# A change to a kernel

A Trainium2 kernel in raw Bass. Each change is traced through the code before it is run; then its result is given, and at the end why.

## The inputs

From the reference program:

~~~python
kernel_name = 'mk_gnn_resnorm_d2_gnn_r8_09f1d0'
~~~

The reference program's inputs, by name, type and shape:

~~~text
x: float32 [12500, 128]
src: int32 [200000]
dst: int32 [200000]
edge_type_8: int32 [200000]
L0_gnn_node_proj_w: float32 [128, 128]
L0_gnn_node_proj_b: float32 [128]
L0_gnn_edge_W: float32 [2, 8, 128, 128]
L0_gnn_edge_b: float32 [2, 8, 128]
L0_gnn_gru_wih: float32 [2, 384, 128]
L0_gnn_gru_whh: float32 [2, 384, 128]
L0_gnn_gru_bih: float32 [2, 384]
L0_gnn_gru_bhh: float32 [2, 384]
L0_gnn_out_w: float32 [128, 128]
L0_gnn_out_b: float32 [128]
L1_gnn_W1: float32 [128, 128]
L1_gnn_R1: float32 [128, 128]
L1_gnn_W2: float32 [128, 128]
L1_gnn_R2: float32 [128, 128]
L1_gnn_W3: float32 [128, 128]
L1_gnn_Wh: float32 [128, 128]
L1_gnn_bh: float32 [128]
~~~

## The kernel

This version passes the check below. Parts that the changes do not touch are left out, as marked.

~~~python
# ... lines 1 to 3 stand in the diff
from concourse.alu_op_type import AluOpType as ALU
F32 = mybir.dt.float32
I32 = mybir.dt.int32
BF16 = mybir.dt.bfloat16
ACT = mybir.ActivationFunctionType
AX_X = mybir.AxisListType.X
P = 128
GROUP = 4
WINDOW_LOG2 = 7
# ... lines 13 to 18 stand in the diff
EPS = 1e-5
def gnn_kernel(nc, x, src, dst, edge_type, proj_w, proj_b, edge_w, gru_wih, gru_whh, gru_bih,
               gru_bhh, out_w, out_b, w1, r1, w2, r2, w3, wh, bh, out):
    nodes, feat = x.shape
    edges = src.shape[0]
# ... lines 24 to 27 left out
    full_chunks = nodes // CHUNK
    tail_nodes = nodes - full_chunks * CHUNK
    assert full_chunks % 2 == 0 and 0 < tail_nodes
    chunks = full_chunks + 1
    tail_tiles = -(-tail_nodes // P)
    turns = -(-edges // (P * SLOTS))
    turns += turns % 2
    edge_tiles = turns * SLOTS
    groups = edge_tiles // GROUP
    blocks = -(-edge_tiles // P)
    full_rows = edges // P
    rest_edges = edges - full_rows * P
    used_tiles = full_rows + (rest_edges > 0)
    last_groups = max(1, -(-(used_tiles - (turns - 1) * SLOTS) // GROUP))
# ... lines 42 to 47 stand in the diff
    gathered += [conv_tables[0], conv_tables[1], conv_tables[0]]
    state_dram = nc.dram_tensor("state_dram", (P, nodes), F32, kind="Internal").ap()
    x1_dram = nc.dram_tensor("x1_dram", (nodes, feat), F32, kind="Internal").ap()
    with ExitStack() as ctx:
        def sb(name, shape, dt=F32):
            return ctx.enter_context(nc.sbuf_tensor(name, shape, dt))
        def sem(name):
            return ctx.enter_context(nc.semaphore(name))
        sums = sb("sums", [P, 2, sums_width])
        idx = sb("idx", [P, edge_tiles], I32)
        offset = sb("offset", [P, edge_tiles])
# ... lines 59 to 70 stand in the diff
        window_iota = sb("window_iota", [P, WINDOW])
        proj_wt = sb("proj_wt", [P, P])
        edge_wt = sb("edge_wt", [P, layers, types * P])
        gru_wt = sb("gru_wt", [P, layers, 2, gates * P])
        out_wt = sb("out_wt", [P, P])
        conv_w = sb("conv_w", [P, 6, P])
# ... lines 77 to 83 stand in the diff
        rstd = sb("rstd", [P, TILES])
        rows = sb("rows", [P, SLOTS, feat])
        onehot = sb("onehot", [P, 2, GROUP, WINDOW])
# ... lines 87 to 89 left out
        node_in = nodes_region[:, 0:2 * CHUNK].rearrange("p (u j d) -> p u j d", u=2, d=P)
        left = nodes_region[:, 2 * CHUNK:4 * CHUNK].rearrange("p (u n) -> p u n", u=2)
        tmp = nodes_region[:, 4 * CHUNK:8 * CHUNK].rearrange("p (u n) -> p u n", u=4)
        wide = nodes_region[:, 8 * CHUNK:8 * CHUNK + WIDE * types * P].rearrange("p (u n) -> p u n", u=WIDE)
        state_in = sb("state_in", [P, 2, CHUNK])
        state_out = sb("state_out", [P, 2, CHUNK])
# ... lines 96 to 104 left out
        def row_part(words):
            nonlocal at_row
            at_row += words
            assert at_row <= 2 * sums_width
            return sums_flat[0:1, at_row - words:at_row]
        ext_row = row_part(2 * stage_words).rearrange("p (k n) -> p k n", k=2)
        group_row = row_part(2 * groups).rearrange("p (k n) -> p k n", k=2)
        turn_row = row_part(turns)
# ... lines 113 to 120 stand in the diff
        weights_in = sem("weights_in")
        bias_in = sem("bias_in")
        raw_in = sem("raw_in")
# ... lines 124 to 133 left out
        group_step = sem("group_step")
        base_kept = sem("base_kept")
        base_spread = sem("base_spread")
# ... lines 137 to 154 left out
        def width(c):
            return tail_nodes if isinstance(c, int) and c == full_chunks else CHUNK
        def tiles_of(c):
            n = width(c)
# ... lines 159 to 178 stand in the diff
                eng.wait_ge(semaphore, (c - depth) * per + per)
        def move_rows(eng, c, table, buf, load, semaphore):
            if width(c) == CHUNK:
                d = table[bass.ds(c * CHUNK, CHUNK), :].rearrange("(j p) d -> p j d", p=P)
                eng.dma_start(buf if load else d, d if load else buf).then_inc(semaphore, 16)
                return
            for j, at, n in tiles_of(c):
                d = table[c * CHUNK + at:c * CHUNK + at + n, :]
                buf_j = buf[0:n, j, :]
                eng.dma_start(buf_j if load else d, d if load else buf_j).then_inc(semaphore, 16)
# ... lines 189 to 205 left out
        def setup_sync(sp):
            sp.wait_ge(staged_zero, 3)
            for k, a in enumerate((dst, src, edge_type)):
# ... lines 209 to 213 left out
                if rest_edges:
                    sp.dma_start(stage_int[last_full:last_full + 1, k, last, 0:rest_edges],
                                 a[full_rows * P:edges].rearrange("(p e) -> p e", p=1)).then_inc(edges_in, 16)
            for k, n, block_in in raw_loads:
                sp.dma_start(raw_w[:, k:k + n, :] if n > 1 else raw_w[:, k, :], block_in).then_inc(raw_in, 16)
            sp.dma_start(proj_bias[:, :], proj_b.rearrange("(p a) -> p a", a=1)).then_inc(bias_in, 16)
            for k, w in enumerate(conv_ws):
                sp.dma_start(conv_w[:, k, :], w).then_inc(weights_in, 16)
            for layer in range(layers):
                for k, b in enumerate((gru_bih, gru_bhh)):
# ... lines 224 to 231 stand in the diff
            for k, value in enumerate((nodes, 0, 0)):
                pool.memset(stage_int[:, k, last, :], value).then_inc(staged_zero, 1)
            pool.iota(chunk_end_row, [[CHUNK, chunks]], base=CHUNK, channel_multiplier=0,
                      allow_small_or_imprecise_dtypes=True)
# ... lines 236 to 241 stand in the diff
            pool.memset(ident[:, :], 0.0).then_inc(ident_zero, 1)
            pool.wait_ge(ident_zero, 1)
            pool.affine_select(out=ident[:, :], in_=ident[:, :], compare_op=ALU.not_equal, fill=1.0, base=0,
# ... lines 245 to 249 left out
        def setup_vector(dve):
# ... lines 251 to 283 left out
            dve.wait_ge(group_step, 7)
            dve.tensor_single_scalar(plan_cell[0:1, 3:4], plan_cell[0:1, 2:3], WINDOW_LOG2,
                                     ALU.logical_shift_right).then_inc(group_step, 1)
            dve.wait_ge(group_step, 8)
            dve.tensor_scalar(plan_cell[0:1, 0:1], plan_cell[0:1, 3:4], 1.0, None, ALU.add).then_inc(group_step, 1)
            shape = [1, chunks, turns]
            dve.tensor_tensor(before_row, turn_row.rearrange("p (c i) -> p c i", c=1).broadcast_to(shape),
                              chunk_end_row.rearrange("p (c i) -> p c i", i=1).broadcast_to(shape),
                              ALU.is_lt).then_inc(group_step, 1)
            dve.memset(end_row[:, 0:1], 0.0)
            dve.wait_ge(group_step, 10)
            dve.tensor_reduce(end_row[:, 1:chunks + 1], before_row, AX_X, ALU.add).then_inc(group_step, 1)
# ... lines 296 to 314 stand in the diff
            dve.wait_ge(base_spread, 1)
            dve.wait_ge(turn_out, 2 * blocks)
            by_group = offset[:, :].rearrange("p (g t) -> p g t", t=GROUP)
            dve.tensor_tensor(by_group, by_group,
                              bank[:, 0, 0:groups].rearrange("p (g a) -> p g a", a=1).broadcast_to([P, groups, GROUP]),
                              ALU.subtract).then_inc(group_step, 1)
        def setup_tensor(pe):
            pe.wait_ge(const_ready, 3)
            pe.wait_ge(raw_in, 16 * len(raw_loads))
            for k in range(n_raw):
                pe.transpose(raw_bank(k), raw_w[:, k, :], ident[:, :]).then_inc(raw_turned, 1)
# ... lines 326 to 389 left out
        def edge_pool(pool, number, rounds):
            def hand(i, v):
                pool.tensor_copy(idx_ring[:, v, :], idx[:, bass.ds(i * SLOTS, 2 * SLOTS)]).then_inc(idx_ready, 1)
            def take_pair(r, n, v):
                i = n * 2
                for u in range(2):
                    turn = pool.snap((rounds * number + r) * turns + i + u)
                    for g, _ in turn_groups(i + u):
# ... lines 398 to 402 left out
                        for k in range(g * GROUP, (g + 1) * GROUP):
                            at = u * SLOTS + k
# ... lines 405 to 407 left out
            looped = (turns // 2 - 1) // 2
# ... lines 409 to 416 left out
        def edge_rounds(engine, eng, number, rounds):
# ... lines 418 to 425 left out
            elif engine == "vector":
                first_windows(eng)
                with eng.Fori(0, rounds) as r:
# ... lines 429 to 433 left out
                    eng.wait_ge(onehot_ready, (rounds * number + r) * (turns * TURN_GROUPS) + turns * TURN_GROUPS)
                    eng.tensor_scalar(window_iota[:, :], window_iota[:, :], float(WINDOW), None, ALU.add)
                    eng.tensor_scalar(window_row, window_row, float(WINDOW), float(nodes), ALU.add,
# ... lines 437 to 455 stand in the diff
            return {name: sem(f"{tag}_{name}") for name in names}
        def type_bank(j, half, pairs):
            return (6 if pairs == 1 or j % 2 else 4) + half
        def type_rows_tensor(pe, ph, layer, pairs):
            def stage(c, q):
                pe.wait_ge(ph["left_ready"], c + 1)
                for j, at, n in tiles_of(c):
                    for h, copied in enumerate((ph["type_out_0"], ph["type_out_1"])):
                        if j >= pairs or not isinstance(c, int) or c >= 1:
                            pe.wait_ge(copied, c * TILES + (j - pairs + 1))
                        pe.matmul(bank[0:n, type_bank(j, h, pairs), :], left[:, q, at:at + n], edge_wt[:, layer, h * CHUNK:(h + 1) * CHUNK],
                                  start=True, stop=True).then_inc(ph["type_made"], 1)
            return stage
        def type_rows_copy(act, ph, pairs):
            def stage(c, q):
                for j, at, n in tiles_of(c):
                    if not isinstance(c, int) or c >= 1:
                        act.wait_ge(ph["type_stored"][j], c * 16)
                    for half, out_sem in enumerate((ph["type_out_0"], ph["type_out_1"])):
                        act.wait_ge(ph["type_made"], (c * TILES + j) * 2 + half + 1)
                        act.copy(wide[0:n, j, half * CHUNK:(half + 1) * CHUNK],
                                 bank[0:n, type_bank(j, half, pairs), :]).then_inc(out_sem, 1)
            return stage
        def type_rows_store(sp, ph, table):
            def stage(c, q):
                for j, at, n in tiles_of(c):
                    gate(sp, (ph["type_out_0"], c * TILES + j + 1), (ph["type_out_1"], c * TILES + j + 1))
                    sp.dma_start(table[bass.ds(c * CHUNK + at, n), :],
                                 wide[0:n, j, :]).then_inc(ph["type_stored"][j], 16)
# ... lines 485 to 490 left out
        def pair_sems(ph, tag, names, parts=2):
# ... lines 492 to 496 left out
        def wait_chunk(eng, ph, c, q):
            eng.wait_ge(ph["x_in"][q], 16 * moves(c, q) if isinstance(c, int) else (c - q) * 8 + 16)
        def buffer_stored(eng, semaphores, c, q):
            if not isinstance(c, int) or c >= 2:
                eng.wait_ge(semaphores[q], (c - q) * 8)
        def store_state(sp, ph, ready, buf):
            def stage(c, q):
                gate(sp, (ph[ready], c + 1))
                sp.dma_start(state_dram[:, cols(c)], buf[:, q, 0:width(c)]).then_inc(ph["state_stored"][q], 16)
            return stage
        def load_state(sp, ph, used):
            def stage(c, q):
                if not isinstance(c, int) or c >= 2:
                    gate(sp, (ph[used], c - 1))
                sp.dma_start(state_in[:, q, 0:width(c)], state_dram[:, cols(c)]).then_inc(ph["state_loaded"][q], 16)
# ... lines 512 to 521 left out
        def project_phase(engine, eng):
            ph = project
            if engine == "sync":
                def load(c, q):
                    if not isinstance(c, int) or c >= 2:
                        gate(eng, (ph["x_turned"], c - 1))
                    move_rows(eng, c, x, node_in[:, q], True, ph["x_in"][q])
                def end():
                    type_rows_end(eng, ph)
                    state_stores_end(eng, ph)
                return [(load, 0), (store_state(eng, ph, "left_ready", left), 2),
                        (type_rows_store(eng, ph, type_tables[0]), 3)], end
            if engine == "tensor":
                def turn(c, q):
                    wait_chunk(eng, ph, c, q)
                    reuse(eng, ph["xt_ready"], c)
                    for j, at, n in tiles_of(c):
                        mm = eng.transpose(bank[:, 2, at:at + n], node_in[0:n, q, j, :], ident[0:n, 0:n])
# ... lines 540 to 546 left out
                def end():
                    eng.wait_ge(base_kept, 1)
                    eng.matmul(bank[:, 0, 0:groups], ones[0:1, :], base_float[:, :], start=True,
                               stop=True).then_inc(base_spread, 1)
# ... lines 551 to 553 left out
            if engine == "scalar":
                def keep(c, q):
# ... lines 556 to 558 left out
                    eng.copy(tmp[:, q, 0:n], bank[:, 2, 0:n]).then_inc(ph["xt_ready"], 1)
                def relu(c, q):
                    n = width(c)
                    eng.wait_ge(ph["projected"], c + 1)
                    left_free(eng, ph, c, q)
                    eng.activation(left[:, q, 0:n], bank[:, 3, 0:n], ACT.Relu,
                                   bias=proj_bias[:, 0:1]).then_inc(ph["left_ready"], 1)
                return [(keep, 0), (relu, 1), (type_rows_copy(eng, ph, 2), 2)], nothing
            def end():
                eng.wait_ge(group_step, 19)
                eng.memset(sums[:, 0, :], 0.0)
                eng.memset(sums[:, 1, :], 1.0)
            return [], end
        def gru_tensor(pe, ph, layer):
# ... lines 573 to 578 stand in the diff
                    for k, (side, g) in enumerate(terms):
                        moving = state_in[:, q, 0:n] if side else sums[:, 0, cols(c)]
                        mm = pe.matmul(bank[:, b, 0:n], gru_wt[:, layer, side, g * P:(g + 1) * P], moving,
                                       start=(k == 0), stop=(k == len(terms) - 1))
                mm.then_inc(ph["gates_made"], 1)
            return stage
        def gru_scalar_gates(act, ph, layer):
            def stage(c, q):
                n = width(c)
                act.wait_ge(ph["gates_made"], c + 1)
                reuse(act, ph["blended"], c)
                for g in range(2):
                    act.activation(tmp[:, g, 0:n], bank[:, 2 + g, 0:n], ACT.Sigmoid,
                                   bias=rz_bias[:, layer, g:g + 1]).then_inc(ph["rz_ready"], 1)
            return stage
        def gru_vector_candidate(dve, ph, layer):
            def stage(c, q):
                n = width(c)
                dve.wait_ge(ph["rz_ready"], c * 2 + 1)
                reuse(dve, ph["blended"], c)
                dve.scalar_tensor_tensor(out=tmp[:, 2, 0:n], in0=bank[:, 5, 0:n],
                                         scalar=gate_bias[:, layer, 1, 2:3], in1=tmp[:, 0, 0:n],
                                         op0=ALU.add, op1=ALU.mult).then_inc(ph["cand_step"], 1)
                dve.wait_ge(ph["rz_ready"], c * 2 + 2)
                dve.wait_ge(ph["cand_step"], c + 1)
                dve.tensor_tensor(tmp[:, 2, 0:n], tmp[:, 2, 0:n], bank[:, 4, 0:n], ALU.add).then_inc(ph["gates_free"], 1)
            return stage
        def gru_scalar_tanh(act, ph, layer):
            def stage(c, q):
                n = width(c)
                act.wait_ge(ph["gates_free"], c + 1)
                act.activation(tmp[:, 3, 0:n], tmp[:, 2, 0:n], ACT.Tanh,
                               bias=gate_bias[:, layer, 0, 2:3]).then_inc(ph["cand_ready"], 1)
            return stage
        def gru_vector_blend(dve, ph, wait_left):
            def stage(c, q):
# ... lines 615 to 620 left out
                dve.tensor_tensor(tmp[:, 2, 0:n], tmp[:, 2, 0:n], tmp[:, 1, 0:n], ALU.mult).then_inc(ph["blend_step"], 1)
                dve.wait_ge(ph["blend_step"], c * 3 + 2)
                dve.tensor_tensor(tmp[:, 2, 0:n], tmp[:, 2, 0:n], tmp[:, 3, 0:n], ALU.add).then_inc(ph["blend_step"], 1)
                dve.wait_ge(ph["blend_step"], c * 3 + 3)
                dve.tensor_scalar(left[:, q, 0:n], tmp[:, 2, 0:n], 0.0, None, ALU.max).then_inc(ph["blended"], 1)
            return stage
        def gru_phase(tag, names):
            ph = phase_sems(tag, ["gates_made", "gates_free", "rz_ready", "cand_step", "cand_ready", "blend_step",
# ... lines 629 to 635 stand in the diff
            if engine == "sync":
                def end():
                    type_rows_end(eng, ph)
                    state_stores_end(eng, ph)
# ... lines 640 to 662 stand in the diff
                for j, at, m in tiles_of(c):
                    mm = pe.matmul(bank[0:m, 6, j * P:(j + 1) * P], buf(q)[:, at:at + m], conv_w[:, w, :],
# ... lines 665 to 684 stand in the diff
                gate(sp, (ph["table_out"], c + 1))
                move_rows(sp, c, table, wide[:, q, 0:CHUNK].rearrange("p (j d) -> p j d", d=P), False,
                          ph["table_stored"][q])
            return stage
# ... lines 689 to 703 stand in the diff
                    op = dve.bn_stats(stat[0:m, j, :], node_in[0:m, q, j, :])
                op.then_inc(ph["norm_step"], 1)
# ... lines 706 to 708 left out
                op.then_inc(ph["norm_step"], 1)
                dve.wait_ge(ph["rstd_ready"], c * 2 + 1)
                for m, j0, j1 in spans:
                    op = dve.reciprocal(rstd[0:m, j0:j1], rstd[0:m, j0:j1])
                op.then_inc(ph["rstd_ready"], 1)
                dve.wait_ge(ph["rstd_ready"], c * 2 + 2)
# ... lines 715 to 717 left out
                op.then_inc(ph["normed"], 1)
            return stage
# ... lines 720 to 726 stand in the diff
        def normed_store(sp, ph, table):
            def stage(c, q):
                gate(sp, (ph["normed"], c + 1))
                move_rows(sp, c, table, node_in[:, q], False, ph["normed_stored"][q])
            return stage
# ... lines 732 to 759 stand in the diff
                def end():
                    stores_end(eng, ph["normed_stored"])
                    stores_end(eng, ph["table_stored"])
                    state_stores_end(eng, ph)
                return [(load_state(eng, ph, "blended"), 0), (load_again(eng, ph, x), 0),
                        (normed_store(eng, ph, x1_dram), 1), (store_state(eng, ph, "kept", state_out), 1),
                        (conv_rows_store(eng, ph, conv_tables[0]), 2)], end
            if engine == "tensor":
# ... lines 768 to 815 stand in the diff
            ph, root, nxt = convs[k], 2 * k + 1, 2 * k + 2
            keeps = k == 0
            if engine == "sync":
                def end():
# ... lines 820 to 831 stand in the diff
                return [(root_term, 0), (conv_rows_tensor(eng, ph, nxt, lambda q: left[:, q]), 1)], nothing
# ... lines 833 to 861 stand in the diff
            if engine == "sync":
# ... lines 863 to 878 stand in the diff
        def following(engine, eng):
            for number, phase in enumerate(phases):
                stages, end = phase(engine, eng)
                if engine == "vector":
                    first_windows(eng)
                    eng.wait_ge(windows_set, number + 1)
                if engine in ("tensor", "vector"):
                    stages = [(edge_stage(engine, eng, number), 0)] + stages
# ... lines 887 to 893 left out
        def apart(engine, eng):
            rounds = eng.snap(eng.value_load(plan_cell[0:1, 0:1], min_val=1, max_val=nodes // WINDOW + 2))
            for number, phase in enumerate(phases):
                edge_rounds(engine, eng, number, rounds)
                barrier(eng, engine)
                stages, end = phase(engine, eng)
# ... lines 900 to 904 left out
        def passes(engine, eng):
            stages, end = project_phase(engine, eng)
# ... lines 907 to 965 left out
~~~

## The check

Each version is built for the chip and then run in the instruction-level simulator with its race detector on. The run must end, and the outputs must be finite and agree with the reference within bounds. A version can fail by a data race, a semaphore race, a deadlock, NaN or inf, wrong values, a read of memory that it has not written, or a refusal by the build. The simulator fills memory that was never written with NaN and refuses most reads of bytes that still belong to an earlier tile.

## Change 1, to the kernel above

~~~diff
--- before.py
+++ after.py
@@ -1,3 +1,4 @@
+import math
 from contextlib import ExitStack
 import concourse.bass as bass
 from concourse import mybir
@@ -13,6 +14,7 @@
 WINDOW = 1 << WINDOW_LOG2
 SLOTS = 24
 TURN_GROUPS = SLOTS // GROUP
+SPREAD = 8
 CHUNK = 512
 TILES = CHUNK // P
 WIDE = TILES
@@ -42,6 +44,12 @@
     left_out = TURN_GROUPS - last_groups
     sums_width = nodes + WINDOW
     assert groups <= 512
+    def turns_below(n):
+        if n >= nodes:
+            return turns
+        tile = (edges / P) * math.sqrt(n / nodes) + SPREAD
+        return min(turns, int(tile) // SLOTS + 1)
+    turn_end = [0] + [turns_below((c + 1) * CHUNK) for c in range(chunks)]
     type_tables = [nc.dram_tensor(f"type_table{u}", (nodes, types * feat), F32, kind="Internal").ap() for u in range(2)]
     conv_tables = [nc.dram_tensor(f"conv_table{u}", (nodes, feat), F32, kind="Internal").ap() for u in range(2)]
     gathered = [t.rearrange("n (t d) -> (n t) d", t=types) for t in type_tables]
@@ -59,12 +67,10 @@
         group_rows = sb("group_rows", [P, groups], I32)
         base_row = group_rows[0:1, :]
         window_row = group_rows[32:33, :]
-        turn_ends = group_rows[64:65, 0:chunks + 1]
         plan_cell = sb("plan_cell", [1, 4], I32)
         ident = sb("ident", [P, P])
         ones = sb("ones", [P, P])
         ones_bf16 = sb("ones_bf16", [P, P], BF16)
-        base_float = sb("base_float", [1, groups])
         zero = sb("zero", [P, 1])
         eps = sb("eps", [P, 1])
         window_iota0 = sb("window_iota0", [P, WINDOW])
@@ -77,7 +83,13 @@
         proj_bias = sb("proj_bias", [P, 1])
         gate_bias = sb("gate_bias", [P, layers, 2, gates])
         rz_bias = sb("rz_bias", [P, layers, 2])
-        bias_rows = sb("bias_rows", [1, 2, P])
+        out_bias = sb("out_bias", [1, P])
+        head_bias = sb("head_bias", [P, P])
+        node_tiles = (chunks - 1) * TILES + tail_tiles
+        deg = sb("deg", [P, node_tiles])
+        inv_deg = sb("inv_deg", [P, node_tiles])
+        sqrt_deg = sb("sqrt_deg", [P, node_tiles])
+        dinv = sb("dinv", [P, node_tiles])
         idx_ring = sb("idx_ring", [P, 2, 2 * SLOTS], I32)
         stat = sb("stat", [P, TILES, 6])
         moments = sb("moments", [P, TILES, 2])
@@ -113,8 +125,10 @@
         before_row = row_part(chunks * turns).rearrange("p (c i) -> p c i", c=chunks)
         chunk_end_row = row_part(chunks)
         end_row = row_part(chunks + 1)
-        check_row = row_part(chunks + turns)
+        check_row = row_part(chunks + turns + 1)
+        limit_row = row_part(chunks)
         plan_row = row_part(8)
+        base_float = row_part(groups)
         bank = ctx.enter_context(nc.psum_tensor("bank", [P, 8, 512], F32))
         staged_zero = sem("staged_zero")
         edges_in = sem("edges_in")
@@ -159,20 +173,17 @@
             return [(j, j * P, min(P, n - j * P)) for j in range(-(-n // P))]
         def cols(c):
             return bass.ds(c * CHUNK, width(c))
+        def per_row(values, c, m, j0, j1):
+            return values[0:m, bass.ds(c * TILES + j0, j1 - j0)].rearrange("p (j a) -> p j a", a=1).broadcast_to(
+                [m, j1 - j0, P])
+        def spans_of(c):
+            return [(P, 0, TILES)] if width(c) == CHUNK else [(m, j, j + 1) for j, _, m in tiles_of(c)]
+        def by_tile(buf, m, j0, j1):
+            return buf[0:m, j0 * P:j1 * P].rearrange("p (j d) -> p j d", d=P)
         def sweep(eng, stages):
-            most = max(lag for _, lag in stages)
-            first = most + 2 + most % 2
-            for s in range(first):
+            for s in range(chunks + max(lag for _, lag in stages)):
                 for stage, lag in stages:
-                    if s - lag >= 0:
-                        stage(s - lag, (s - lag) % 2)
-            with eng.Fori(first // 2, full_chunks // 2) as pair:
-                for u in range(2):
-                    for stage, lag in stages:
-                        stage(pair * 2 + (u - lag), (u - lag) % 2)
-            for s in range(full_chunks, chunks + most):
-                for stage, lag in stages:
-                    if s - lag < chunks:
+                    if 0 <= s - lag < chunks:
                         stage(s - lag, (s - lag) % 2)
         def reuse(eng, semaphore, c, depth=1, per=1):
             if not isinstance(c, int) or c >= depth:
@@ -224,8 +235,8 @@
                     for g in range(gates):
                         sp.dma_start(gate_bias[:, layer, k, g:g + 1],
                                      b[layer, g * P:(g + 1) * P].rearrange("(p a) -> p a", a=1)).then_inc(weights_in, 16)
-            for k, b in enumerate((out_b, bh)):
-                sp.dma_start(bias_rows[0:1, k, :], b.rearrange("(a n) -> a n", a=1)).then_inc(weights_in, 16)
+            sp.dma_start(out_bias[:, :], out_b.rearrange("(a n) -> a n", a=1)).then_inc(weights_in, 16)
+            sp.dma_start(head_bias[:, :], bh.rearrange("(a n) -> a n", a=1).broadcast_to([P, P])).then_inc(weights_in, 16)
         n_edge_loads = 3 * (1 + (last_full > 0) + (rest_edges > 0))
         n_weight_loads = len(conv_ws) + layers * 2 * gates + 2
         def setup_pool(pool):
@@ -236,6 +247,7 @@
             pool.iota(window_iota0[:, :], [[1, WINDOW]], base=0, channel_multiplier=0,
                       allow_small_or_imprecise_dtypes=True).then_inc(const_ready, 1)
             pool.memset(zero[:, :], 0.0)
+            pool.memset(deg[:, :], 1.0)
             pool.memset(eps[:, :], EPS)
             pool.memset(ones_bf16[:, :], 1.0)
             pool.memset(ones[:, :], 1.0).then_inc(const_ready, 1)
@@ -296,19 +308,19 @@
             dve.wait_ge(group_step, 11)
             dve.memset(end_row[:, chunks:chunks + 1], float(turns)).then_inc(group_step, 1)
             dve.wait_ge(group_step, 12)
-            dve.tensor_copy(turn_ends, end_row).then_inc(group_step, 1)
-            dve.tensor_tensor(check_row[:, 0:chunks], end_row[:, 1:chunks + 1], end_row[:, 0:chunks],
+            for c in range(chunks):
+                dve.memset(limit_row[:, c:c + 1], float(turn_end[c + 1]))
+            dve.memset(check_row[:, chunks + turns:chunks + turns + 1], 0.0).then_inc(group_step, 1)
+            dve.wait_ge(group_step, 13)
+            dve.tensor_tensor(check_row[:, 0:chunks], limit_row, end_row[:, 1:chunks + 1],
                               ALU.subtract).then_inc(group_step, 1)
             dve.tensor_tensor(check_row[:, chunks:chunks + turns - 1], turn_row[:, 1:turns],
                               turn_row[:, 0:turns - 1], ALU.subtract).then_inc(group_step, 1)
             dve.tensor_scalar(check_row[:, chunks + turns - 1:chunks + turns], plan_row[:, 0:1], -1.0,
                               float(WINDOW - 1), ALU.mult, ALU.add).then_inc(group_step, 1)
             dve.wait_ge(group_step, 16)
-            dve.tensor_scalar(check_row[:, 0:chunks], check_row[:, 0:chunks], -1.0, None,
-                              ALU.add).then_inc(group_step, 1)
+            dve.tensor_reduce(plan_row[:, 1:2], check_row, AX_X, ALU.min).then_inc(group_step, 1)
             dve.wait_ge(group_step, 17)
-            dve.tensor_reduce(plan_row[:, 1:2], check_row, AX_X, ALU.min).then_inc(group_step, 1)
-            dve.wait_ge(group_step, 18)
             dve.tensor_scalar(plan_cell[0:1, 1:2], plan_row[:, 1:2], 0.0, None, ALU.is_ge).then_inc(group_step, 1)
             dve.wait_ge(weights_in, 16 * n_weight_loads)
             dve.tensor_tensor(rz_bias[:, :, :], gate_bias[:, :, 0, 0:2], gate_bias[:, :, 1, 0:2], ALU.add)
@@ -437,19 +449,14 @@
                                       ALU.min).then_inc(windows_set, 1)
         def edge_stage(engine, eng, number):
             def stage(c, q):
-                def load(k):
-                    return eng.snap(eng.value_load(group_rows[64:65, bass.ds(k, 1)], min_val=0, max_val=turns))
                 run = turn_tensor if engine == "tensor" else turn_vector
-                if isinstance(c, int) and c == full_chunks:
-                    until, start = turns, load(c)
-                    with eng.If_lt(eng.to_reg(start), turns - 1):
-                        with eng.Fori(start, turns - 1) as i:
-                            run(eng, number, i, number == 0)
+                start, until = turn_end[c], turn_end[c + 1]
+                looped = min(until, turns - 1)
+                if looped > start:
+                    with eng.Fori(start, looped) as i:
+                        run(eng, number, i, number == 0)
+                if until == turns and start < turns:
                     run(eng, number, turns - 1, number == 0)
-                else:
-                    until = load(c + 1)
-                    with eng.Fori(load(c), until) as i:
-                        run(eng, number, i, number == 0)
                 eng.wait_ge(sums_added, (number * turns + until) * TURN_GROUPS + 2)
             return stage
         def phase_sems(tag, names):
@@ -573,6 +580,8 @@
             def stage(c, q):
                 n = width(c)
                 reuse(pe, ph["gates_free"], c)
+                if ph is update1:
+                    reuse(pe, ph["deg_kept"], c)
                 pe.wait_ge(ph["state_loaded"][q], (c - q) * 8 + 16)
                 into = ((2, ((0, 0), (1, 0))), (3, ((0, 1), (1, 1))), (4, ((0, 2),)), (5, ((1, 2),)))
                 for b, terms in into:
@@ -629,7 +638,7 @@
                                   "blended"] + names)
             ph["left_ready"] = ph["blended"]
             return pair_sems(ph, tag, ["state_loaded", "state_stored"])
-        update1 = gru_phase("update1", ["type_made", "type_out_0", "type_out_1"])
+        update1 = gru_phase("update1", ["type_made", "type_out_0", "type_out_1", "deg_made", "deg_kept", "deg_done"])
         pair_sems(update1, "update1", ["type_stored"], WIDE)
         def update1_phase(engine, eng):
             ph = update1
@@ -640,23 +649,42 @@
                 return [(load_state(eng, ph, "blended"), 0), (store_state(eng, ph, "blended", left), 1),
                         (type_rows_store(eng, ph, type_tables[1]), 1)], end
             if engine == "tensor":
-                return [(gru_tensor(eng, ph, 0), 0), (type_rows_tensor(eng, ph, 1, 1), 1)], nothing
+                def degrees(c, q):
+                    eng.wait_ge(ph["rz_ready"], c * 2 + 1)
+                    for j, at, m in tiles_of(c):
+                        mm = eng.matmul(bank[0:m, 2, j:j + 1], sums[:, 1, bass.ds(c * CHUNK + at, m)], ident[:, 0:1],
+                                        start=True, stop=True)
+                    mm.then_inc(ph["deg_made"], 1)
+                return [(degrees, 1), (gru_tensor(eng, ph, 0), 0), (type_rows_tensor(eng, ph, 1, 1), 1)], nothing
             if engine == "scalar":
+                def end():
+                    eng.wait_ge(ph["deg_done"], 1)
+                    eng.activation(sqrt_deg[:, :], deg[:, :], ACT.Sqrt).then_inc(ph["deg_done"], 1)
                 return [(gru_scalar_gates(eng, ph, 0), 0), (gru_scalar_tanh(eng, ph, 0), 0),
-                        (type_rows_copy(eng, ph, 1), 1)], nothing
+                        (type_rows_copy(eng, ph, 1), 1)], end
             if engine == "vector":
+                def keep_degrees(c, q):
+                    eng.wait_ge(ph["deg_made"], c + 1)
+                    for m, j0, j1 in spans_of(c):
+                        op = eng.tensor_copy(deg[0:m, bass.ds(c * TILES + j0, j1 - j0)], bank[0:m, 2, j0:j1])
+                    op.then_inc(ph["deg_kept"], 1)
                 def clear(c, q):
                     n = width(c)
                     eng.tensor_copy(sums[:, 0, cols(c)], zero[:, 0:1].broadcast_to([P, n]))
                 def end():
                     eng.memset(sums[:, 0, nodes:sums_width], 0.0)
-                return [(gru_vector_candidate(eng, ph, 0), 0),
+                    eng.wait_ge(ph["deg_kept"], chunks)
+                    eng.reciprocal(inv_deg[:, :], deg[:, :]).then_inc(ph["deg_done"], 1)
+                    eng.wait_ge(ph["deg_done"], 2)
+                    eng.reciprocal(dinv[:, :], sqrt_deg[:, :])
+                return [(keep_degrees, 1), (gru_vector_candidate(eng, ph, 0), 0),
                         (gru_vector_blend(eng, ph, lambda c, q: left_free(eng, ph, c, q)), 0), (clear, 0)], end
             return [], nothing
+        def table_rows(q):
+            return wide[:, q, 0:CHUNK]
         def conv_rows_tensor(pe, ph, w, buf, wait_banks=None):
             def stage(c, q):
-                n = width(c)
-                pe.wait_ge(ph["scaled"], c + 1)
+                pe.wait_ge(ph["kept"], c + 1)
                 reuse(pe, ph["table_out"], c)
                 if wait_banks:
                     wait_banks(c)
@@ -665,20 +693,26 @@
                                    start=True, stop=True)
                 mm.then_inc(ph["table_made"], 1)
                 reuse(pe, ph["loops_out"], c)
-                pe.matmul(bank[:, 7, 0:n], conv_w[:, w, :], buf(q)[:, 0:n], start=True,
-                          stop=True).then_inc(ph["loops_made"], 1)
-            return stage
-        def conv_rows_scalar(act, ph):
-            def stage(c, q):
-                n = width(c)
-                act.wait_ge(ph["table_made"], c + 1)
+                pe.wait_ge(ph["table_out"], c + 1)
+                for j, at, m in tiles_of(c):
+                    mm = pe.transpose(bank[:, 7, at:at + m], table_rows(q)[0:m, j * P:(j + 1) * P], ident[0:m, 0:m])
+                mm.then_inc(ph["loops_made"], 1)
+            return stage
+        def conv_rows_vector(dve, ph):
+            def stage(c, q):
+                dve.wait_ge(ph["table_made"], c + 1)
+                reuse(dve, ph["loops_made"], c, 2)
                 if not isinstance(c, int) or c >= 2:
-                    act.wait_ge(ph["table_stored"][q], (c - q) * 8)
-                for m, j0, j1 in [(P, 0, TILES)] if n == CHUNK else [(m, j, j + 1) for j, _, m in tiles_of(c)]:
-                    op = act.copy(wide[0:m, q, j0 * P:j1 * P], bank[0:m, 6, j0 * P:j1 * P])
+                    dve.wait_ge(ph["table_stored"][q], (c - q) * 8)
+                for m, j0, j1 in spans_of(c):
+                    op = dve.tensor_tensor(by_tile(table_rows(q), m, j0, j1), by_tile(bank[:, 6], m, j0, j1),
+                                           per_row(inv_deg, c, m, j0, j1), ALU.mult)
                 op.then_inc(ph["table_out"], 1)
+            return stage
+        def loops_scalar(act, ph):
+            def stage(c, q):
                 act.wait_ge(ph["loops_made"], c + 1)
-                act.copy(sums[:, 0, cols(c)], bank[:, 7, 0:n]).then_inc(ph["loops_out"], 1)
+                act.copy(sums[:, 0, cols(c)], bank[:, 7, 0:width(c)]).then_inc(ph["loops_out"], 1)
             return stage
         def conv_rows_store(sp, ph, table):
             def stage(c, q):
@@ -689,15 +723,15 @@
         def stores_end(sp, sems):
             for u in range(2):
                 sp.wait_ge(sems[u], 16 * moves(chunks - 1, u))
-        def norm_vector(dve, ph, b):
+        def norm_vector(dve, ph, added):
             def stage(c, q):
                 tiles = tiles_of(c)
                 wait_chunk(dve, ph, c, q)
                 dve.wait_ge(ph["rows_made"], c + 1)
-                spans = [(P, 0, TILES)] if width(c) == CHUNK else [(m, j, j + 1) for j, _, m in tiles]
+                spans = spans_of(c)
                 for m, j0, j1 in spans:
                     r = node_in[0:m, q, j0:j1, :]
-                    op = dve.tensor_tensor(r, r, bank[0:m, b, j0 * P:j1 * P].rearrange("p (j d) -> p j d", d=P), ALU.add)
+                    op = dve.tensor_tensor(r, r, added(c, q, m, j0, j1), ALU.add)
                 op.then_inc(ph["norm_step"], 1)
                 dve.wait_ge(ph["norm_step"], c * 3 + 1)
                 for j, _, m in tiles:
@@ -720,7 +754,7 @@
         def norm_scalar(act, ph):
             def stage(c, q):
                 act.wait_ge(ph["norm_step"], c * 3 + 3)
-                for m, j0, j1 in [(P, 0, TILES)] if width(c) == CHUNK else [(m, j, j + 1) for j, _, m in tiles_of(c)]:
+                for m, j0, j1 in spans_of(c):
                     op = act.activation(rstd[0:m, j0:j1], moments[0:m, j0:j1, 1], ACT.Sqrt, bias=eps[0:m, 0:1])
                 op.then_inc(ph["rstd_ready"], 1)
             return stage
@@ -732,28 +766,29 @@
         def load_again(sp, ph, table):
             def stage(c, q):
                 if not isinstance(c, int) or c >= 2:
-                    turned_too = [(ph["normed_turned"], c - 1)] if ph is update2 else []
+                    turned_too = [(ph["scaled"], c - 1)] if ph is update2 else []
                     gate(sp, (ph["normed_stored"][q], (c - q) * 8), *turned_too)
                 move_rows(sp, c, table, node_in[:, q], True, ph["x_in"][q])
             return stage
-        def out_rows_tensor(pe, ph, b, w, bias, lag_sem, wait_bank=None):
-            def stage(c, q):
-                pe.wait_ge(lag_sem, c + 1)
+        def out_rows_tensor(pe, ph, b, w, bias, buf, lag_sem=None, wait_bank=None):
+            def stage(c, q):
+                if lag_sem:
+                    pe.wait_ge(lag_sem, c + 1)
                 if not isinstance(c, int) or c >= 1:
                     pe.wait_ge(ph["norm_step"], (c - 1) * 3 + 1)
                 if wait_bank:
                     wait_bank(c)
                 for j, at, m in tiles_of(c):
-                    pe.matmul(bank[0:m, b, j * P:(j + 1) * P], left[:, q, at:at + m], w, start=True, stop=False)
-                    mm = pe.matmul(bank[0:m, b, j * P:(j + 1) * P], ones[0:1, 0:m], bias, start=False, stop=True)
+                    mm = pe.matmul(bank[0:m, b, j * P:(j + 1) * P], buf(c, q, at, m), w, start=True, stop=bias is None)
+                    if bias is not None:
+                        mm = pe.matmul(bank[0:m, b, j * P:(j + 1) * P], ones[0:1, 0:m], bias, start=False, stop=True)
                 mm.then_inc(ph["rows_made"], 1)
             return stage
         update2 = gru_phase("update2", ["rows_made", "norm_step", "rstd_ready", "normed", "normed_turned", "scaled",
-                                        "kept", "table_made", "table_out", "loops_made", "loops_out", "inverted",
-                                        "dinv_ready"])
+                                        "kept", "table_made", "table_out", "loops_made", "loops_out"])
         pair_sems(update2, "update2", ["x_in", "normed_stored", "table_stored"])
-        def scaled_buf(q):
-            return wide[:, q, CHUNK:2 * CHUNK]
+        def scaled_rows(q):
+            return wide[:, 2 + q, 0:CHUNK]
         def update2_phase(engine, eng):
             ph = update2
             if engine == "sync":
@@ -768,48 +803,46 @@
                 def rows_bank(c):
                     reuse(eng, ph["table_out"], c)
                 def turn(c, q):
-                    eng.wait_ge(ph["normed"], c + 1)
+                    eng.wait_ge(ph["scaled"], c + 1)
                     reuse(eng, ph["kept"], c)
                     reuse(eng, ph["loops_out"], c)
                     for j, at, m in tiles_of(c):
-                        mm = eng.transpose(bank[:, 7, at:at + m], node_in[0:m, q, j, :], ident[0:m, 0:m])
+                        mm = eng.transpose(bank[:, 7, at:at + m], scaled_rows(q)[0:m, j * P:(j + 1) * P], ident[0:m, 0:m])
                     mm.then_inc(ph["normed_turned"], 1)
                 def conv_banks(c):
                     eng.wait_ge(ph["norm_step"], c * 3 + 1)
                     eng.wait_ge(ph["kept"], c + 1)
-                return [(conv_rows_tensor(eng, ph, 0, scaled_buf, conv_banks), 2),
-                        (out_rows_tensor(eng, ph, 6, out_wt[:, :], bias_rows[0:1, 0, :], ph["blended"], rows_bank), 1),
+                return [(conv_rows_tensor(eng, ph, 0, lambda q: state_out[:, q], conv_banks), 2),
+                        (out_rows_tensor(eng, ph, 6, out_wt[:, :], out_bias[0:1, :],
+                                         lambda c, q, at, m: left[:, q, at:at + m], ph["blended"], rows_bank), 1),
                         (gru_tensor(eng, ph, 1), 0), (turn, 1)], nothing
             if engine == "scalar":
-                def dinv(c, q):
-                    eng.wait_ge(ph["inverted"], c + 1)
-                    eng.activation(sums[:, 1, cols(c)], sums[:, 1, cols(c)], ACT.Sqrt).then_inc(ph["dinv_ready"], 1)
                 def keep(c, q):
                     n = width(c)
-                    eng.wait_ge(ph["scaled"], c + 1)
+                    eng.wait_ge(ph["normed_turned"], c + 1)
+                    reuse(eng, ph["table_made"], c, 2)
                     buffer_stored(eng, ph["state_stored"], c, q)
                     eng.copy(state_out[:, q, 0:n], bank[:, 7, 0:n]).then_inc(ph["kept"], 1)
-                return [(conv_rows_scalar(eng, ph), 2), (dinv, 0), (norm_scalar(eng, ph), 1),
+                return [(loops_scalar(eng, ph), 2), (norm_scalar(eng, ph), 1),
                         (gru_scalar_gates(eng, ph, 1), 0), (gru_scalar_tanh(eng, ph, 1), 0), (keep, 1)], nothing
             if engine == "vector":
-                def invert(c, q):
-                    eng.reciprocal(sums[:, 1, cols(c)], sums[:, 1, cols(c)]).then_inc(ph["inverted"], 1)
                 def scale(c, q):
-                    n = width(c)
-                    eng.wait_ge(ph["normed_turned"], c + 1)
-                    eng.wait_ge(ph["dinv_ready"], c + 1)
-                    reuse(eng, ph["loops_made"], c, 2)
-                    eng.tensor_tensor(scaled_buf(q)[:, 0:n], bank[:, 7, 0:n], sums[:, 1, cols(c)],
-                                      ALU.mult).then_inc(ph["scaled"], 1)
+                    eng.wait_ge(ph["normed"], c + 1)
+                    reuse(eng, ph["normed_turned"], c, 2)
+                    for m, j0, j1 in spans_of(c):
+                        op = eng.tensor_tensor(by_tile(scaled_rows(q), m, j0, j1), node_in[0:m, q, j0:j1, :],
+                                               per_row(sqrt_deg, c, m, j0, j1), ALU.mult)
+                    op.then_inc(ph["scaled"], 1)
                 def end():
                     eng.tensor_single_scalar(idx[:, :], idx[:, :], types_log2, ALU.logical_shift_right)
                 blend = gru_vector_blend(eng, ph, lambda c, q: reuse(eng, ph["rows_made"], c, 2))
-                return [(invert, 0), (norm_vector(eng, ph, 6), 1), (gru_vector_candidate(eng, ph, 1), 0), (blend, 0),
-                        (scale, 1)], end
+                def added(c, q, m, j0, j1):
+                    return by_tile(bank[:, 6], m, j0, j1)
+                return [(conv_rows_vector(eng, ph), 2), (norm_vector(eng, ph, added), 1), (scale, 1),
+                        (gru_vector_candidate(eng, ph, 1), 0), (blend, 0)], end
             return [], nothing
         def conv_phase_sems(tag):
-            ph = phase_sems(tag, ["root_made", "conv_step", "kept", "scaled", "table_made", "table_out",
-                                  "loops_made", "loops_out"])
+            ph = phase_sems(tag, ["root_made", "joined", "kept", "table_made", "table_out", "loops_made", "loops_out"])
             return pair_sems(ph, tag, ["table_stored", "state_loaded", "state_stored"])
         convs = [conv_phase_sems("conv1"), conv_phase_sems("conv2")]
         def conv_phase(engine, eng, k):
@@ -820,12 +853,12 @@
                     stores_end(eng, ph["table_stored"])
                     if keeps:
                         state_stores_end(eng, ph)
-                keep = [(store_state(eng, ph, "kept", state_out), 1)] if keeps else []
+                keep = [(store_state(eng, ph, "kept", left), 1)] if keeps else []
                 return [(load_state(eng, ph, "root_made"), 0)] + keep + [(conv_rows_store(eng, ph, conv_tables[(k + 1) % 2]), 1)], end
             if engine == "tensor":
                 def root_term(c, q):
                     n = width(c)
-                    reuse(eng, ph["conv_step"], c, 2, per=2)
+                    reuse(eng, ph["joined"], c, 2)
                     eng.wait_ge(ph["state_loaded"][q], (c - q) * 8 + 16)
                     eng.matmul(bank[:, 2 + q, 0:n], conv_w[:, root, :], state_in[:, q, 0:n], start=True,
                                stop=True).then_inc(ph["root_made"], 1)
@@ -833,29 +866,21 @@
             if engine == "scalar":
                 def keep(c, q):
                     n = width(c)
-                    eng.wait_ge(ph["conv_step"], c * 2 + 2)
-                    buffer_stored(eng, ph["state_stored"], c, q)
-                    eng.activation(state_out[:, q, 0:n], tmp[:, q, 0:n], ACT.Relu).then_inc(ph["kept"], 1)
-                return ([(keep, 0)] if keeps else []) + [(conv_rows_scalar(eng, ph), 1)], nothing
+                    eng.wait_ge(ph["joined"], c + 1)
+                    reuse(eng, ph["table_made"], c, 2)
+                    if keeps:
+                        buffer_stored(eng, ph["state_stored"], c, q)
+                    eng.activation(left[:, q, 0:n], sums[:, 0, cols(c)], ACT.Relu).then_inc(ph["kept"], 1)
+                return [(keep, 0), (loops_scalar(eng, ph), 1)], nothing
             if engine == "vector":
-                def end(c, q):
+                def join(c, q):
                     n = width(c)
-                    if keeps:
-                        reuse(eng, ph["kept"], c, 2)
-                    eng.tensor_tensor(tmp[:, q, 0:n], sums[:, 0, cols(c)], sums[:, 1, cols(c)],
-                                      ALU.mult).then_inc(ph["conv_step"], 1)
-                    eng.wait_ge(ph["conv_step"], c * 2 + 1)
                     eng.wait_ge(ph["root_made"], c + 1)
-                    eng.tensor_tensor(tmp[:, q, 0:n], tmp[:, q, 0:n], bank[:, 2 + q, 0:n],
-                                      ALU.add).then_inc(ph["conv_step"], 1)
-                    eng.wait_ge(ph["conv_step"], c * 2 + 2)
-                    reuse(eng, ph["loops_made"], c, 2)
-                    eng.scalar_tensor_tensor(out=left[:, q, 0:n], in0=tmp[:, q, 0:n], scalar=0.0,
-                                             in1=sums[:, 1, cols(c)], op0=ALU.max,
-                                             op1=ALU.mult).then_inc(ph["scaled"], 1)
-                return [(end, 0)], nothing
+                    eng.tensor_tensor(sums[:, 0, cols(c)], sums[:, 0, cols(c)], bank[:, 2 + q, 0:n],
+                                      ALU.add).then_inc(ph["joined"], 1)
+                return [(join, 0), (conv_rows_vector(eng, ph), 1)], nothing
             return [], nothing
-        final = phase_sems("final", ["conv_out", "rows_made", "norm_step", "rstd_ready", "normed"])
+        final = phase_sems("final", ["rows_made", "norm_step", "rstd_ready", "normed", "biased", "scaled"])
         pair_sems(final, "final", ["x_in", "normed_stored"])
         def final_phase(engine, eng):
             ph = final
@@ -863,16 +888,29 @@
                 return [(load_again(eng, ph, x1_dram), 0), (normed_store(eng, ph, out), 1)], \
                     lambda: stores_end(eng, ph["normed_stored"])
             if engine == "tensor":
-                return [(out_rows_tensor(eng, ph, 6, conv_w[:, 5, :], bias_rows[0:1, 1, :], ph["conv_out"]), 0)], nothing
+                return [(out_rows_tensor(eng, ph, 6, conv_w[:, 5, :], None,
+                                         lambda c, q, at, m: sums[:, 0, bass.ds(c * CHUNK + at, m)]), 0)], nothing
             if engine == "scalar":
                 return [(norm_scalar(eng, ph), 1)], nothing
             if engine == "vector":
-                def last_conv(c, q):
-                    n = width(c)
-                    reuse(eng, ph["rows_made"], c, 2)
-                    eng.tensor_tensor(left[:, q, 0:n], sums[:, 0, cols(c)], sums[:, 1, cols(c)],
-                                      ALU.mult).then_inc(ph["conv_out"], 1)
-                return [(last_conv, 0), (norm_vector(eng, ph, 6), 1)], nothing
+                def add_bias(c, q):
+                    wait_chunk(eng, ph, c, q)
+                    for m, j0, j1 in spans_of(c):
+                        r = node_in[0:m, q, j0:j1, :]
+                        op = eng.tensor_tensor(r, r, head_bias[0:m, :].rearrange("p (a d) -> p a d", a=1).broadcast_to(
+                            [m, j1 - j0, P]), ALU.add)
+                    op.then_inc(ph["biased"], 1)
+                def scale(c, q):
+                    eng.wait_ge(ph["rows_made"], c + 1)
+                    for m, j0, j1 in spans_of(c):
+                        op = eng.tensor_tensor(by_tile(tmp[:, 2 + q], m, j0, j1), by_tile(bank[:, 6], m, j0, j1),
+                                               per_row(dinv, c, m, j0, j1), ALU.mult)
+                    op.then_inc(ph["scaled"], 1)
+                def added(c, q, m, j0, j1):
+                    eng.wait_ge(ph["biased"], c + 1)
+                    eng.wait_ge(ph["scaled"], c + 1)
+                    return by_tile(tmp[:, 2 + q], m, j0, j1)
+                return [(add_bias, 1), (scale, 1), (norm_vector(eng, ph, added), 1)], nothing
             return [], nothing
         phases = [update1_phase, update2_phase, lambda e, eng: conv_phase(e, eng, 0),
                   lambda e, eng: conv_phase(e, eng, 1), final_phase]
~~~

### Trace

1. The hunks in order.
- Import of `math`; `SPREAD = 8`.
- `turns_below` and `turn_end`: Python bounds replace the turn ends read from memory.
- Buffers: `turn_ends` and `bias_rows` go; `base_float` moves into the row area of `sums`; `out_bias`, `head_bias`, `deg`, `inv_deg`, `sqrt_deg`, `dinv` arrive.
- Row area: `check_row` gains a cell; `limit_row` is added.
- `per_row`, `spans_of`, `by_tile` are added; `sweep` is unrolled.
- Setup: bias loads, the `deg` memset, renumbered `group_step`.
- `edge_stage`: static limits.
- update1: degrees through PSUM bank 2; `deg_made`, `deg_kept`, `deg_done`.
- Conv rows: the table is scaled by `inv_deg` on Vector, and the self loop is a transpose of the table rows into bank 7.
- update2, conv and final: scaling moved to rows; new `scaled`, `joined`, `biased`.

2. Does the `group_step` count still reach its waiters? `before_row` gives 10, `end_row` 11, its memset 12. The memset of the last `check_row` cell gives 13, the three check operations 14 to 16, the reduce 17, `plan_cell` 18 and `by_group` 19. Project's `eng.wait_ge(group_step, 19)` is met, now by `by_group` rather than by `plan_cell`. The old total was 20, so a wait for 20 in an omitted line would hang; no printed line has one.

3. `base_float` now lies in bytes that `eng.memset(sums[:, 1, :], 1.0)` overwrites. Can the memset beat the PE read? The PE matmul increments `base_spread`; `by_group` follows `dve.wait_ge(base_spread, 1)`, and the memset waits for 19, which is `by_group`. The renumbering supplies exactly this order. The write of `base_float` stands in omitted lines before `base_kept`.

4. `limit_row` memsets carry no increment, but a later memset on the same strict-FIFO Vector queue gives 13, and the subtract waits for 13. The added `check_row` cell is 0, so the minimum tested `>= 0` keeps its meaning. All `chunks+turns+1` cells are written: 0..chunks-1, then turns-1 differences, the window test, the zero. The assert on `at_row` bounds the room; its total cannot be formed from the printed lines.

5. `edge_stage` limits. With `until < turns`, the Fori covers start to until. With `until == turns` and start below turns-1, the Fori ends at turns-1 and the last turn runs apart. With start equal to turns-1 only the last call runs. With start equal to turns neither runs, and the wait repeats a value already reached. Each turn runs once. If the real ends exceed the bounds, `limit_row - end_row` goes negative and `plan_cell[0:1, 1:2]` becomes 0, for the choice made in omitted lines.

6. The unrolled sweep gives integer `c` everywhere. Chunk 0: `reuse` is skipped. Chunk 2, q 0: `(c-q)*8` = 16, one stored full chunk. For the last chunk, `wait_chunk` uses `moves`. Stages with lag 2 run until s = chunks+1, so no tail is lost.

7. update1, bank 2. At s=1 PE runs `degrees(0)`, waiting `rz_ready` 1, which is the Sigmoid that read bank 2. It writes columns 0..3; each matmul is a single group with `start=True`, so clearing the bank's bits loses nothing. `gru_tensor(1)` waits `deg_kept` 1. Vector's `keep_degrees(0)` stands before `gru_vector_candidate(1)`, so there is no cycle. At s=chunks, `degrees` takes the tail: m rows per tile, columns j. `sums[:, 1, ...]` as stationary times `ident[:, 0:1]` gives partition 0's degree per node. PE has waited on `sums_added` for those columns, and later turns start beyond the chunk under the runtime check.

8. Are all cells of `deg` written? Pool's memset of 1.0 precedes the `ones` memset that increments `const_ready`; PE waits for 3 of those, and Vector's copy follows PE's `deg_made`. Partial tail partitions keep 1.0, so reciprocal and Sqrt stay finite. `deg_done`: Vector makes 1, Scalar waits 1 and makes 2, Vector waits 2. No other increment can meet either wait. `inv_deg` and `sqrt_deg` are therefore complete before Vector's update2 reads. `dinv` has no increment, but is read only in final, many waited Vector operations later.

9. update2 at a middle step s=5. PE: `conv_rows_tensor(3)` waits `kept` 4 (Scalar, step 4), `table_out` 3 and `norm_step` 10, then fills bank 6. Vector's first stage after its edges, `conv_rows_vector(3)`, waits `table_made` 4 and writes `wide[:, 1, ...]`. PE waits `table_out` 4 and transposes into bank 7, whose earlier reader Scalar finished at `kept` 4. Next `out_rows(4)` waits `table_out` 4: bank 6 is free. Vector norms 4 with Scalar's Sqrt, which comes after `loops_scalar(3)`, already fed. `scale(4)` then lets `turn(4)` go; that waits `loops_out` 4, so bank 7 is free. `gru_tensor(5)` stands before `turn`, and Scalar's gates before `keep(4)`. No cycle appears.

10. Buffer reuse in update2. `state_out[q]` is rewritten by `keep(c)` after `table_made` c-1 and the store. `wide[:, q]` waits `loops_made` c-1 and `table_stored`. `wide[:, 2 + q]` waits `normed_turned` c-1. `node_in` reloads after `scaled` c-1 and `normed_stored`. All four are closed.

11. Operands: each Vector operation has at most one PSUM tensor, as `bank[:, 6]` against `inv_deg` in SBUF; SBUF pairs start at partition 0. No new GpSimd operation touches PSUM, which the Trainium skill's PSUM page forbids. `per_row` yields [m, j1-j0, P], matching `by_tile`.

12. Conv at step c: `join` adds bank 2+q into `sums`; `root_term` waits `joined` c-1 before reusing the bank. `keep` waits `joined` and reads `sums`; `loops_scalar(c)` overwrites it after waiting `loops_made` c+1, which PE makes behind its wait for `kept` c+1. `left[q]` waits `table_made` c-1 and, for conv1, the store. The DRAM store follows `kept`, hence `joined`, `root_made` and `state_loaded`, so it cannot overtake the load.

13. Values: state z = sqrt(deg)·h. Table rows zW/deg = hW/sqrt(deg), self loop included. `sums` plus zR equals sqrt(deg) times the wanted sum, and Relu commutes with a positive factor. conv2's root loads the z stored by conv1. Final multiplies `sums` @ wh by `dinv` and adds `head_bias`, replicated by DMA and covered by Vector's `weights_in` wait; the load count remains 2.

14. Final: `out_rows(c)` waits `norm_step` (c-1)*3+1, and that add waits `scaled`, so bank 6 has been read. `biased` orders the two in-place adds. `tmp[:, 2 + q]` is reused only on Vector, behind the earlier norm waits.

15. No fault follows from the printed lines. The riskiest new access is PE's read of `base_float` inside `sums`, closed by `dve.wait_ge(base_spread, 1)` with `eng.wait_ge(group_step, 19)`. What remains open is an omitted waiter on the old count. The forecast is a pass.

Verdict before the run: it passes the check (chance of passing: 80 in 100).

### Result

The version passed the check. It also gave the right result on a Trainium2 chip.

## Why change 1 passed

A near version failed with a data race:

~~~text
RaceCondition: Single-core race (core 0)
READ(sums) without proper synchronization with prior op WRITE(sums) which is Pool instruction #19, but this READ is only synchronized with Pool instructions through #17.
Prior Instruction I-3983 :  PL Memset out=[dt.float32@sums_set+12628:[[25256, 128], [1, 12628]]] mode=Const constant=1065353216 
Current Instruction I-45422 :  PE Matmult wait:S[base_kept]>=1 out=[dt.float32@bank_set:[[4096, 128], [1, 396]]] in=[dt.float32@sums_set+16022:[[25256, 1], [1, 396]], dt.float32@ones_set:[[128, 1], [1, 128]]] start_tensor_calc=True stop_tensor_calc=True tile_size=(32, 128) tile_position=(0, 0)  update:S[base_spread]++1
~~~

From that version to this one:

~~~diff
--- before.py
+++ after.py
@@ -573,5 +573,5 @@
                 return [(keep, 0), (relu, 1), (type_rows_copy(eng, ph, 2), 2)], nothing
             def end():
-                eng.wait_ge(group_step, 18)
+                eng.wait_ge(group_step, 19)
                 eng.memset(sums[:, 0, :], 0.0)
                 eng.memset(sums[:, 1, :], 1.0)
@@ -908,4 +908,6 @@
                     op.then_inc(ph["scaled"], 1)
                 def added(c, q, m, j0, j1):
+                    eng.wait_ge(ph["biased"], c + 1)
+                    eng.wait_ge(ph["scaled"], c + 1)
                     return by_tile(tmp[:, 2 + q], m, j0, j1)
                 return [(add_bias, 1), (scale, 1), (norm_vector(eng, ph, added), 1)], nothing
~~~

The easiest place to break was `base_float`, now a `row_part` of partition 0 of `sums`. Pool's `eng.memset(sums[:, 1, :], 1.0)` overwrites those bytes, and `eng.matmul(bank[:, 0, 0:groups], ones[0:1, :], base_float[:, :], start=True,` reads them.

`eng.wait_ge(group_step, 19)` keeps them apart. After the renumbering the `plan_cell` test makes 18, without waiting for the matmul. `by_group` makes 19 and stands behind `dve.wait_ge(base_spread, 1)`, which that matmul increments. Count 19 therefore implies the read has completed.

The near version waited for 18. Its message pairs the PE matmul, which waits on `base_kept` and updates `base_spread`, with Pool's memset. The memset covers 12628 words from 12628. The read covers 396 words from 16022, inside that span. It is ordered only behind Pool instructions through #17, and the memset is #19.

The literal 19 also stood in the kernel before the change. There it meant the `plan_cell` test (`by_group` made 20), which sufficed because `base_float` had its own buffer.

The deciding rule comes from the code and the message: a wait must stand on a count reached only after the last reader of the bytes.

The trace in hindsight. The forecast was right. Steps 2 and 3 decided it: the recount to 18 for `plan_cell` and 19 for `by_group`, then the chain `base_spread`, `by_group`, memset. The near version's message confirms that danger.

Step 3 rested on left-out lines for the write of `base_float`; the message at least shows the matmul waiting for `base_kept` 1. Steps 4 and 5 left the row area's total and the use of `plan_cell` to unseen lines. The pass settles that the row area's assert holds and that no omitted wait for 20 hangs this run, the doubt of steps 2 and 15. Nothing printed shows whether the inputs of this run had turn ends beyond `turn_end`.

To carry over. When a buffer moves into memory that another engine later clears, or increments of a counting semaphore are removed, recount which instruction meets the clearing engine's wait and check that it follows the last read of the moved buffer.
